# A change to a kernel

A Trainium2 kernel in raw Bass for eight cores. Each change is traced through the code before it is run; then its result is given, and at the end why.

## The inputs

From the reference program:

~~~python
kernel_name = 'mk_recurrent_d1_jaxref_4096_84cf19'
def setup_inputs(seed: int = 0):
    np.random.seed(seed)
    _w = jnp.asarray
    def _L0_attn_setup():
        import math
        import jax, jax.numpy as jnp
        import numpy as np
        NUM_HEADS = 32
        HIDDEN = 4096
        HEAD_DIM = HIDDEN // NUM_HEADS
        NEG_INF = -1e+30
        def _alibi_slopes(n: int) -> jnp.ndarray:
            cp2 = 2 ** math.floor(math.log2(n))
            base = 2.0 ** (-2.0 ** (-(math.log2(cp2) - 3)))
            slopes = base ** np.arange(1, cp2 + 1, dtype=np.float64)
            if cp2 != n:
                extra_base = 2.0 ** (-2.0 ** (-(math.log2(2 * cp2) - 3)))
                rem = min(cp2, n - cp2)
                extra = extra_base ** np.arange(1, 1 + 2 * rem, 2, dtype=np.float64)
                slopes = np.concatenate([slopes, extra])
            return jnp.asarray(slopes, dtype=jnp.float32)
        key = jax.random.key(seed)
        k1, k2, k3 = jax.random.split(key, 3)
        B, S = (2, 2048)
        hidden_states = jax.random.normal(k1, (B, S, HIDDEN), dtype=jnp.float32)
        Wqkv = jax.random.normal(k2, (HIDDEN, NUM_HEADS * HEAD_DIM + 2 * HEAD_DIM), dtype=jnp.float32) * 0.02
        Wo = jax.random.normal(k3, (HIDDEN, HIDDEN), dtype=jnp.float32) * 0.02
        return {'hidden_states': hidden_states, 'Wqkv': Wqkv, 'Wo': Wo}
    _L0_attn_in = _L0_attn_setup()
    def _L0_ffn_setup():
        import jax, jax.numpy as jnp
        import numpy as np
        HIDDEN = 4096
        INTER = 11008
        SPARSITY = 0.5
        def _ternary_weight(key, out_dim, in_dim, sparsity):
            k_mask, k_sign = jax.random.split(key)
            nonzero = jax.random.bernoulli(k_mask, 1.0 - sparsity, (out_dim, in_dim))
            sign = jnp.where(jax.random.bernoulli(k_sign, 0.5, (out_dim, in_dim)), 1.0, -1.0)
            return (nonzero * sign).astype(jnp.float32)
        key = jax.random.key(seed)
        kx, kg, ku, kd, ksg, ksu, ksd = jax.random.split(key, 7)
        x = jax.random.normal(kx, (4, 2048, HIDDEN), dtype=jnp.float32)
        Wg = _ternary_weight(kg, INTER, HIDDEN, SPARSITY)
        Wu = _ternary_weight(ku, INTER, HIDDEN, SPARSITY)
        Wd = _ternary_weight(kd, HIDDEN, INTER, SPARSITY)
        ag = jax.random.uniform(ksg, (INTER,), dtype=jnp.float32, minval=0.5, maxval=1.5) / np.sqrt(HIDDEN)
        au = jax.random.uniform(ksu, (INTER,), dtype=jnp.float32, minval=0.5, maxval=1.5) / np.sqrt(HIDDEN)
        ad = jax.random.uniform(ksd, (HIDDEN,), dtype=jnp.float32, minval=0.5, maxval=1.5) / np.sqrt(INTER)
        return {'x': x, 'Wg': Wg, 'Wu': Wu, 'Wd': Wd, 'ag': ag, 'au': au, 'ad': ad}
    _L0_ffn_in = _L0_ffn_setup()
    _d = {
        "L0_attn_hidden_states": _L0_attn_in["hidden_states"],
        "L0_attn_Wqkv": _L0_attn_in["Wqkv"],
        "L0_attn_Wo": _L0_attn_in["Wo"],
        "L0_ffn_Wg": _L0_ffn_in["Wg"],
        "L0_ffn_Wu": _L0_ffn_in["Wu"],
        "L0_ffn_Wd": _L0_ffn_in["Wd"],
        "L0_ffn_ag": _L0_ffn_in["ag"],
        "L0_ffn_au": _L0_ffn_in["au"],
        "L0_ffn_ad": _L0_ffn_in["ad"],
    }
    _x0 = _d["L0_attn_hidden_states"]
    _d["L0_attn_hidden_states"] = jax.random.normal(jax.random.fold_in(jax.random.key(seed), 1), (2, 4096, 4096), dtype=_x0.dtype)
    del _x0
    return _d
~~~

## The kernel

This version passes the check below. Parts that the changes do not touch are left out, as marked.

~~~python
import math
from contextlib import ExitStack
import numpy as np
import concourse.bass as bass
import concourse.mybir as mybir
from concourse.bass_utils import run_bass_kernel_spmd
F32 = mybir.dt.float32
BF16 = mybir.dt.bfloat16
AF = mybir.ActivationFunctionType
ALU = mybir.AluOpType
AX = mybir.AxisListType
B, S, HID, NH, DH, INTER = 2, 4096, 4096, 32, 128, 11008
HC = HID // 128
IC = INTER // 128
NBLK = S // 128
OWN = 32
TQ = NBLK * OWN
OTH = 128 - OWN
SCALE = 1.0 / math.sqrt(DH)
EPS = 1e-5
# ... lines 21 to 27 stand in the diff
    slopes = base ** np.arange(1, cp2 + 1, dtype=np.float64)
    if cp2 != n:
        extra_base = 2.0 ** (-(2.0 ** (-(math.log2(2 * cp2) - 3))))
        rem = min(cp2, n - cp2)
        extra = extra_base ** np.arange(1, 1 + 2 * rem, 2, dtype=np.float64)
        slopes = np.concatenate([slopes, extra])
    return slopes.astype(np.float64)
SLOPES = _alibi_slopes()
NCH = (16, 32)
def width(half, c):
    return 512 - 32 * (c - 16 * half) if c >= 16 * half else 512
UOFF = ([], [])
UTOT = []
for _h in (0, 1):
    _o = 0
    for _c in range(NCH[_h]):
        UOFF[_h].append(_o)
        _o += width(_h, _c)
    UTOT.append(_o)
def cum(n):
    return 48 * (n // 2) + 16 * (n % 2)
def slot_chunk(n, t):
    if n < 0 or n >= NU:
        return None
    if n % 2 == 1:
        return t
    return t // 2 if t % 2 == 0 else None
M = {}
_c = 16512
def _put(name, nbytes):
    global _c
    M[name] = _c
    _c = (_c + nbytes + 31) // 32 * 32
_put("ones_bf", 256); _put("I_bf", 256); _put("idf", 512)
_put("ag_t", 344); _put("au_t", 344); _put("ad_t", 128)
_put("kpos", 128); _put("skp", 256); _put("mask", 128)
_put("bst", 384); _put("mv", 16); _put("varp", 8); _put("lcol", 8); _put("rstd", 8)
_put("mx", 16); _put("mhi", 8); _put("mlo", 8)
assert _c <= 19840, _c
M["xn"] = 19840
M["ktsb"] = 85376
M["vk"] = 93568
M["u0"] = 101760
M["u1"] = 119168
# ... lines 72 to 81 stand in the diff
M["xntok"] = 134528
M["vT"] = 150912
M["wkv"] = 159104
M["xcv"] = 175488
assert M["xcv"] + 49152 <= 229344
M["atT"] = 101760
M["wo"] = 167296
M["sst"] = 183680
M["hA"] = 19840
M["hB"] = 191872
M["hC"] = 101760
M["wd"] = 159104
M["gE"] = 181632
M["sE"] = 183680
M["xE"] = 187776
assert M["xE"] + 4096 <= 191872 and M["hB"] + 18 * 2048 <= 229344
WDP = ((0, 22), (22, 44), (44, 65), (65, 86))
# ... lines 99 to 106 stand in the diff
        if i + 1 < 32:
            ev.append(("ln", i + 1))
        ev.append(("nm", i))
        for g in range(8):
            ev.append(("tr", i, g))
        if i in (3, 7):
            ev.append(("kv", i // 4))
        if i >= 8 and (i - 8) % 3 == 2:
# ... lines 115 to 129 stand in the diff
    def din(name, shape):
        return nc.dram_tensor(name, shape, F32, kind="ExternalInput").ap()
    x_own = din("x_own", [TQ, HID])
    x_oth = din("x_oth", [S - TQ, HID])
    x_ownT = din("x_ownT", [HC, 128, TQ])
    wq4 = din("wq4", [NH, 128, HC, 128])
    wkv4 = din("wkv4", [2, 128, HC, 128])
    wg4 = din("wg4", [IC, 128, HC, 128])
    wu4 = din("wu4", [IC, 128, HC, 128])
    wd4 = din("wd4", [HC, 128, IC, 128])
    wo4 = din("wo4", [HC, 128, NH, 128])
    agd = din("agd", [128, IC])
    aud = din("aud", [128, IC])
    addv = din("addv", [128, HC])
    kposd = din("kposd", [128, NBLK])
    maskd = din("maskd", [128, OWN])
    ident = din("ident", [128, 128])
    outT = nc.dram_tensor("outT", [HC, 128, TQ], F32, kind="ExternalOutput").ap()
    h_d = nc.dram_tensor("h_d", [IC, 128, TQ], BF16, kind="Internal").ap()
    at_d = nc.dram_tensor("at_d", [NH, 128, TQ], BF16, kind="Internal").ap()
    s_d = nc.dram_tensor("s_d", [HC, 128, TQ], F32, kind="Internal").ap()
    def sb(name, shape, dt, at=None, off=0):
        return nc.alloc_sbuf_tensor_at(name, shape, dt, offset=M[at or name] + off).ap()
# ... lines 153 to 155 left out
    ag_t = sb("ag_t", [128, IC], F32)
    au_t = sb("au_t", [128, IC], F32)
    ad_t = sb("ad_t", [128, HC], F32)
    kpos = sb("kpos", [128, NBLK], F32)
    skp = sb("skp", [128, 2, NBLK], F32)
    mask = sb("mask", [128, OWN], F32)
    bst = sb("bst", [128, 2, 48], F32)
    mv = sb("mv", [128, 2, 2], F32)
    varp = sb("varp", [128, 2, 1], F32)
    lcol = sb("lcol", [128, 2, 1], F32)
    rstd = sb("rstd", [128, 2, 1], F32)
    mx = sb("mx", [128, 4], F32)
    mhi = sb("mhi", [128, 4], BF16)
    mlo = sb("mlo", [128, 4], BF16)
    xn = sb("xn", [128, HC, TQ], BF16)
    ktsb = sb("ktsb", [128, S], BF16)
    vk = sb("vk", [128, NBLK, 128], BF16)
    ub = [sb("u0", [128, UTOT[0]], F32), sb("u1", [128, UTOT[1]], F32)]
    pb = [sb("p0", [128, 2 * UTOT[0]], BF16, at="u0"),
          sb("p1", [128, 2 * UTOT[1]], BF16, at="u1")]
# ... lines 176 to 185 stand in the diff
    xntok = sb("xntok", [128, 2, HID], BF16)
    vT = sb("vT", [128, S], BF16)
    wkv = sb("wkv", [128, 2, HC, 128], BF16)
    xcv = [sb(f"xcv{i}", [128, HC, 384], BF16, at="xcv", off=i * 24576) for i in (0, 1)]
    atT = sb("atT", [128, NH, TQ], BF16)
    wo = sb("wo", [128, 2, HC, 128], BF16)
    sst = sb("sst", [128, 2, TQ], F32)
    hreg = {"hA": (sb("hA", [128, 40, TQ], BF16), 0),
            "hB": (sb("hB", [128, 18, TQ], BF16), 40),
            "hC": (sb("hC", [128, 28, TQ], BF16), 58)}
    wd = sb("wd", [128, 4, 22, 128], BF16)
    gE = sb("gE", [128, 512], F32)
    sE = sb("sE", [128, 2, 512], F32)
    xE = sb("xE", [128, 2, 512], F32)
    def hview(ic, half):
        reg = "hA" if ic < 40 else "hB" if ic < 58 else "hC"
        t, o = hreg[reg]
        return t[:, ic - o, 512 * half:512 * half + 512]
    ktv = ktsb.rearrange("d (j r) -> d j r", r=128)
    vTv = vT.rearrange("d (j r) -> d j r", r=128)
    P = nc.alloc_psum_tensor("P", [128, 8, 512], F32).ap()
    est = ExitStack()
    SM = {}
# ... lines 209 to 217 stand in the diff
    names += [f"hl{j}" for j in range(len(HLOADS))]
    for s_ in names:
        SM[s_] = est.enter_context(nc.semaphore("s_" + s_))
    sched = schedule()
    with nc.Block() as block:
        @block.sync
        def _(q):
            consts = ((idf, ident), (ag_t, agd), (au_t, aud), (ad_t, addv), (kpos, kposd),
                      (mask, maskd))
            for j, (dst, src) in enumerate(consts):
                q.dma_start(dst[:], src[:, :]).then_inc(SM[f"c{j}"], 16)
            for i in range(32):
                if i >= 2:
                    q.wait_ge(SM["xn"], i - 1)
# ... lines 232 to 255 stand in the diff
                            h_d[lo:hi, :, :].rearrange("c p t -> p c t")
                            ).then_inc(SM[f"hl{j}"], 16)
            for oc in range(HC):
                q.wait_ge(SM["oa"], oc + 1)
                q.wait_ge(SM["ob"], oc + 1)
                q.dma_start(s_d[oc, :, :], sst[:, oc % 2, :]).then_inc(SM[f"sd{oc % 2}"], 16)
            for j, (reg, lo, hi) in enumerate(HLOADS):
                if j >= 6:
                    t, o = hreg[reg]
                    q.dma_start(t[:, lo - o:hi - o, :],
                                h_d[lo:hi, :, :].rearrange("c p t -> p c t")
                                ).then_inc(SM[f"hl{j}"], 16)
            q.wait_ge(SM["sd0"], 16 * 16)
            q.wait_ge(SM["sd1"], 16 * 16)
            for e in range(2 * HC + 2):
                if e >= 2:
                    oc, half = (e - 2) // 2, e % 2
                    q.wait_ge(SM["o"], e - 1)
                    q.dma_start(outT[oc, :, 512 * half:512 * half + 512], xE[:, half, :]
                                ).then_inc(SM[f"out{half}"], 16)
                if e < 2 * HC:
                    oc, half = e // 2, e % 2
                    q.dma_start(sE[:, half, :], s_d[oc, :, 512 * half:512 * half + 512]
                                ).then_inc(SM[f"sl{half}"], 16)
                    if e >= 2:
                        q.wait_ge(SM[f"out{half}"], 16 * oc)
                    q.dma_start(xE[:, half, :], x_ownT[oc, :, 512 * half:512 * half + 512]
                                ).then_inc(SM[f"xl{half}"], 16)
            q.wait_ge(SM["out0"], 16 * HC)
            q.wait_ge(SM["out1"], 16 * HC)
        @block.gpsimd
        def _(g):
            g.dma_start(I_bf[:], ident[:, :]).then_inc(SM["c6"], 16)
            for f in range(2):
# ... lines 290 to 311 stand in the diff
                        g.wait_ge(SM["dm"], 4 * (oc - 1) + pc + 1)
                    g.dma_start(wd[:, pc, 0:hi - lo, :], wd4[oc, :, lo:hi, :]
                                ).then_inc(SM[f"wd{pc}"], 16)
        @block.tensor
        def _(t):
            t.wait_ge(SM["c6"], 16)
            t.wait_ge(SM["c0"], 16)
            t.wait_ge(SM["ones"], 1)
            def tr(i, g):
                k = 8 * i + g
                t.wait_ge(SM["xn"], i + 1)
                if k >= 2:
                    t.wait_ge(SM["trev"], k - 1)
                for c in range(4):
                    cc = 4 * g + c
                    ins = t.matmul(P[:, S_BK[k % 2], c * 128:(c + 1) * 128],
                                   xntok[:, i % 2, cc * 128:(cc + 1) * 128], I_bf[:],
                                   start=True, stop=True)
                ins.then_inc(SM["trp"], 1)
            def kv(x):
# ... lines 332 to 335 left out
                for f in range(2):
                    for cc in range(HC):
                        if x < 2:
                            out = P[:, (PV_BK, RS_BK)[f], :]
                            rhs = xn[:, cc, 512 * x:512 * x + 512]
                        else:
                            out = P[:, (PV_BK, RS_BK)[f], 0:384]
                            rhs = xcv[x % 2][:, cc, :]
                        ins = t.matmul(out, wkv[:, f, cc, :], rhs,
                                       start=(cc == 0), stop=(cc == HC - 1))
                    ins.then_inc(SM["kv"], 1)
            def vt(q):
                t.wait_ge(SM["kve"], 20)
                if q >= 2:
                    t.wait_ge(SM["vte"], q - 1)
                else:
                    t.wait_ge(SM["trev"], 256)
                for c in range(4):
                    j = 4 * q + c
# ... lines 355 to 377 stand in the diff
                        t.wait_ge(SM["mxr"], n)
                elif c == 1 and n >= 1:
                    t.wait_ge(SM["mbe"], n)
                if k >= 2:
                    t.wait_ge(SM["u"], k - 1)
                t.matmul(P[:, S_BK[k % 2], 0:N], ktsb[:, c * 128:(c + 1) * 128],
                         qt[:, h % 2, 512 * half + 512 - N:512 * half + 512],
                         start=True, stop=True).then_inc(SM["s"], 1)
            def weigh(n, c):
                half = n % 2
                k = cum(n) + c
                N = width(half, c)
                first, last_c = c == 0, c == NCH[half] - 1
                t.wait_ge(SM["p"], k + 1)
                if first and n >= 1:
                    t.wait_ge(SM["at"], n)
                pr = pb[half][:, 2 * UOFF[half][c]:2 * UOFF[half][c] + N]
                t.matmul(P[:, PV_BK, 512 - N:512], vk[:, c, :], pr, start=first, stop=last_c)
                t.matmul(P[:, RS_BK, 512 - N:512], ones_bf[:], pr, start=first, stop=last_c
                         ).then_inc(SM["pv"], 1)
            def top(n):
                t.wait_ge(SM["acc"], n + 1)
                t.wait_ge(SM["u"], cum(n + 1))
                for b in range(4):
                    ins = t.transpose(P[:, S_BK[0], b * 128:(b + 1) * 128],
                                      acc[:, n % 2, b * 128:(b + 1) * 128], idf[:])
                ins.then_inc(SM["tm"], 1)
            def spread(n):
                t.wait_ge(SM["mx"], n + 1)
                for b in range(4):
                    o = P[:, S_BK[1], b * 128:(b + 1) * 128]
                    t.matmul(o, mhi[:, b:b + 1].to_broadcast([128, 128]), I_bf[:],
                             start=True, stop=False)
                    ins = t.matmul(o, mlo[:, b:b + 1].to_broadcast([128, 128]), I_bf[:],
                                   start=False, stop=True)
                ins.then_inc(SM["mbp"], 1)
            def pair(n, s_):
                c = slot_chunk(n, s_)
                if c is not None:
                    score(n, c)
                if n >= 1 and s_ >= LAG:
# ... lines 419 to 451 stand in the diff
                elif ev[0] == "kv":
# ... lines 453 to 479 stand in the diff
            for oc in range(HC):
                if oc >= 4:
                    t.wait_ge(SM["gE"], 2 * oc - 6)
                for pc, (lo, hi) in enumerate(WDP):
                    t.wait_ge(SM[f"wd{pc}"], 16 * (oc + 1))
                    for ic in range(lo, hi):
                        if oc == 0 and ic in first_ic:
                            t.wait_ge(SM[f"hl{first_ic[ic]}"], 16)
                        for half in range(2):
                            ins = t.matmul(P[:, 2 * (oc % 4) + half, :], wd[:, pc, ic - lo, :],
                                           hview(ic, half), start=(ic == 0), stop=(ic == IC - 1))
                            if ic == IC - 1 and half == 0:
                                ins.then_inc(SM["ea"], 1)
                    ins.then_inc(SM["dm"], 1)
        @block.vector
        def _(v):
            v.memset(ones_bf[:], 1.0).then_inc(SM["ones"], 1)
# ... lines 497 to 500 left out
            def ln(i):
                v.wait_ge(SM[f"x{i % 2}"], 16 * (i // 2 + 1))
                for j in range(8):
                    ins = v.bn_stats(bst[:, i % 2, j * 6:(j + 1) * 6],
                                     xtile[:, i % 2, j * 512:(j + 1) * 512])
                ins.then_inc(SM["bs"], 1)
# ... lines 507 to 511 left out
            def nm(i):
# ... lines 513 to 515 left out
                v.tensor_scalar(xntok[:, i % 2, :], xtile[:, i % 2, :], mv[:, i % 2, 0:1],
                                rstd[:, i % 2, 0:1], ALU.subtract, ALU.mult
                                ).then_inc(SM["xn"], 1)
            def head_bias(h):
                v.tensor_scalar(skp[:, h % 2, :], kpos[:], float(SLOPES[h]), None, ALU.mult
                                ).then_inc(SM["skp"], 1)
            def shift(n, c):
                half = n % 2
                N = width(half, c)
                o = UOFF[half][c]
                if c == 0:
                    v.wait_ge(SM["mbe"], n + 1)
                    v.wait_ge(SM["ac"], cum(n + 1))
                v.tensor_tensor(ub[half][:, o:o + N], ub[half][:, o:o + N],
                                mb[:, n % 2, 512 - N:512], ALU.subtract).then_inc(SM["w"], 1)
            def greatest(n, c):
                half = n % 2
                N = width(half, c)
                o = UOFF[half][c]
                v.wait_ge(SM["u"], cum(n) + c + 1)
                if c >= 16 * half:
                    v.tensor_tensor(ub[half][:, o:o + OWN], ub[half][:, o:o + OWN], mask[:],
                                    ALU.add).then_inc(SM["mk"], 1)
                    nmk[0] += 1
                    v.wait_ge(SM["mk"], nmk[0])
                if c == 0:
                    if n >= 2:
                        v.wait_ge(SM["tm"], n - 1)
                    ins = v.tensor_copy(acc[:, n % 2, :], ub[half][:, o:o + N])
                else:
                    v.wait_ge(SM["ac"], nac[0])
                    ins = v.tensor_tensor(acc[:, n % 2, 512 - N:512],
                                          acc[:, n % 2, 512 - N:512], ub[half][:, o:o + N],
                                          ALU.max)
                ins.then_inc(SM["ac"], 1)
                nac[0] += 1
                if c == NCH[half] - 1:
                    v.wait_ge(SM["ac"], nac[0])
                    v.nop().then_inc(SM["acc"], 1)
            def pair(n, s_):
                if n < NU and s_ == 0 and n % 2 == 0 and n // 2 + 1 < NH:
                    head_bias(n // 2 + 1)
                if n >= 1:
                    c = slot_chunk(n - 1, s_)
                    if c is not None:
                        shift(n - 1, c)
# ... lines 562 to 595 stand in the diff
            for ev in sched:
                if ev[0] == "ln":
                    ln(ev[1])
                elif ev[0] == "nm":
# ... lines 600 to 611 stand in the diff
                              ).then_inc(SM["ob"], 1)
            for e in range(2 * HC):
                oc, half = e // 2, e % 2
                v.wait_ge(SM["gE"], e + 1)
                v.wait_ge(SM[f"sl{half}"], 16 * (oc + 1))
                v.tensor_tensor(sE[:, half, :], gE[:], sE[:, half, :], ALU.mult
                                ).then_inc(SM["gs"], 1)
                v.wait_ge(SM["gs"], e + 1)
                v.wait_ge(SM[f"xl{half}"], 16 * (oc + 1))
                v.tensor_tensor(xE[:, half, :], xE[:, half, :], sE[:, half, :], ALU.add
                                ).then_inc(SM["o"], 1)
        @block.scalar
        def _(s):
            s.wait_ge(SM["c1"], 16)
            s.wait_ge(SM["c3"], 16)
            def ln(i):
                s.wait_ge(SM["stat"], i + 1)
                s.activation(lcol[:, i % 2, :], varp[:, i % 2, :], AF.Ln).then_inc(SM["ln"], 1)
                s.wait_ge(SM["ln"], i + 1)
                if i >= 2:
                    s.wait_ge(SM["xn"], i - 1)
                s.activation(rstd[:, i % 2, :], lcol[:, i % 2, :], AF.Exp, scale=-0.5
                             ).then_inc(SM["rstd"], 1)
            def tr(i, g):
                k = 8 * i + g
                s.wait_ge(SM["trp"], k + 1)
                if i < 8:
                    dst = xn[:, 4 * g:4 * g + 4, i * 128:(i + 1) * 128]
# ... lines 640 to 643 left out
                    dst = xcv[x % 2][:, 4 * g:4 * g + 4, j * 128:(j + 1) * 128]
                s.activation(dst, P[:, S_BK[k % 2], :].rearrange("p (c t) -> p c t", t=128),
                             AF.Copy).then_inc(SM["trev"], 1)
            def kv(x):
                for f, dst in ((0, ktv), (1, vTv)):
                    s.wait_ge(SM["kv"], 2 * x + f + 1)
                    bk = (PV_BK, RS_BK)[f]
                    if x < 2:
                        d = dst[:, 16 * x:16 * x + 16, 0:OWN]
                        src = P[:, bk, :].rearrange("d (j r) -> d j r", r=OWN)
                    else:
                        d = dst[:, 4 * (x - 2):4 * (x - 2) + 4, OWN:128]
                        src = P[:, bk, 0:384].rearrange("d (j r) -> d j r", r=OTH)
                    s.activation(d, src, AF.Copy).then_inc(SM["kve"], 1)
            def vt(q):
                s.wait_ge(SM["vtp"], q + 1)
# ... lines 660 to 668 stand in the diff
                k = cum(n) + c
                N = width(half, c)
                o = UOFF[half][c]
# ... lines 672 to 679 stand in the diff
                half = n % 2
                N = width(half, c)
                o = UOFF[half][c]
                s.wait_ge(SM["w"], cum(n) + c + 1)
                s.activation(pb[half][:, 2 * o:2 * o + N], ub[half][:, o:o + N], AF.Exp
                             ).then_inc(SM["p"], 1)
            def pair(n, s_):
                c = slot_chunk(n, s_)
                if c is not None:
                    biased(n, c)
                if n >= 1:
# ... lines 691 to 710 stand in the diff
                    ln(ev[1])
                elif ev[0] == "tr":
                    tr(ev[1], ev[2])
                elif ev[0] == "kv":
# ... lines 715 to 730 stand in the diff
                             ).then_inc(SM["oa"], 1)
            for e in range(2 * HC):
                oc, half = e // 2, e % 2
                if half == 0:
                    s.wait_ge(SM["ea"], oc + 1)
                else:
                    s.wait_ge(SM["dm"], 4 * oc + 4)
                if e >= 1:
                    s.wait_ge(SM["gs"], e)
                else:
                    s.wait_ge(SM["sd0"], 16 * 16)
                    s.wait_ge(SM["sd1"], 16 * 16)
                s.activation(gE[:], P[:, 2 * (oc % 4) + half, :], AF.Silu,
                             scale=ad_t[:, oc:oc + 1]).then_inc(SM["gE"], 1)
    est.close()
    return nc
# ... lines 747 to 752 left out
def _stage(inputs):
# ... lines 754 to 761 left out
    shared = {
        "wq4": lay(Wqkv[:, :HID].reshape(HC, 128, NH, 128).transpose(2, 1, 0, 3)),
        "wkv4": lay(Wqkv[:, HID:].reshape(HC, 128, 2, 128).transpose(2, 1, 0, 3)),
        "wg4": lay(Wg.reshape(IC, 128, HC, 128).transpose(0, 3, 2, 1)),
        "wu4": lay(Wu.reshape(IC, 128, HC, 128).transpose(0, 3, 2, 1)),
        "wd4": lay(Wd.reshape(HC, 128, IC, 128).transpose(0, 3, 2, 1)),
        "wo4": lay(Wo.reshape(NH, 128, HC, 128).transpose(2, 1, 0, 3)),
        "agd": lay(np.asarray(inputs["L0_ffn_ag"]).reshape(IC, 128).T),
        "aud": lay(np.asarray(inputs["L0_ffn_au"]).reshape(IC, 128).T),
# ... lines 771 to 774 left out
    for c in range(8):
# ... lines 776 to 779 left out
        in_maps.append({
# ... lines 781 to 800 left out
~~~

## The check

Each version is built for the chip and then run in the instruction-level simulator with its race detector on. The run must end, and the outputs must be finite and agree with the reference within bounds. A version can fail by a data race, a semaphore race, a deadlock, NaN or inf, wrong values, a read of memory that it has not written, or a refusal by the build. The simulator fills memory that was never written with NaN and refuses most reads of bytes that still belong to an earlier tile.

## Change 1, to the kernel above

~~~diff
--- before.py
+++ after.py
@@ -21,7 +21,9 @@
 NEG = -1e30
 NU = 2 * NH
 SLOTS = 32
-LAG = 2
+LAG = 4
+RING = 4
+TAIL = 5
 def _alibi_slopes(n=NH):
     cp2 = 2 ** math.floor(math.log2(n))
     base = 2.0 ** (-(2.0 ** (-(math.log2(cp2) - 3))))
@@ -72,10 +74,9 @@
 M["acc"] = 169344
 M["mb"] = 173440
 M["qt"] = 177536
-M["wq"] = 181632
-M["rz"] = 189824
-M["at"] = 191872
-M["wring"] = 193920
+M["rz"] = 181632
+M["at"] = 183680
+M["wring"] = 185728
 M["sgs"] = 218496
 M["hst"] = 222592
 M["xtile"] = 101760
@@ -99,8 +100,19 @@
 HLOADS = [("hA", 0, 10), ("hA", 10, 20), ("hA", 20, 30), ("hA", 30, 40),
           ("hB", 40, 49), ("hB", 49, 58),
           ("hC", 58, 67), ("hC", 67, 76), ("hC", 76, 86)]
-S_BK = (3, 4)
-PV_BK, RS_BK, Q_BK = 5, 6, 7
+S_BK = (4, 5)
+PV_BK, RS_BK = 6, 7
+def main_items():
+    ffn = [(kind, ic) for ic in range(IC) for kind in ("g", "u")]
+    items, done = [("q", 0)], 0
+    total = len(ffn) + NH - 1 - TAIL
+    for h in range(1, NH):
+        upto = int(total * (2 * h - 1) / (NU + 1) - h) // 2 * 2
+        items += ffn[done:upto] + [("q", h)]
+        done = upto
+    return items + ffn[done:]
+ITEMS = main_items()
+NPAIR = 32 * len(ITEMS)
 def schedule():
     ev = [("ln", 0)]
     for i in range(32):
@@ -115,15 +127,45 @@
             ev.append(("kv", 2 + (i - 8) // 3))
     for q in range(8):
         ev.append(("vt", q))
-    ev.append(("q0", 0))
-    ev.append(("q0", 1))
+    pos, released = 0, 0
+    def main(upto):
+        nonlocal pos
+        if upto > pos:
+            ev.append(("m", pos, upto))
+            pos = upto
+    def release():
+        nonlocal released
+        while released < pos // 32:
+            ev.append(("rel", released))
+            released += 1
+    main(32)
+    release()
+    bound = 12
+    total = NPAIR - 32 - 32 * TAIL
     for n in range(NU + 1):
+        base = 32 + total * n // (NU + 1)
+        share = 32 + total * (n + 1) // (NU + 1) - base - bound
+        load = []
+        for t in range(SLOTS):
+            w = 300
+            for m in (n - 1, n):
+                c = slot_chunk(m, t)
+                w += 0 if c is None else width(m % 2, c)
+            load.append(w)
+        acc = 0
         for t in range(SLOTS):
             ev.append(("pair", n, t))
-        ev.append(("bd", n))
-    for ic in range(IC):
-        for k in range(4):
-            ev.append(("ffn", ic, k))
+            release()
+            acc += load[t]
+            main(base + share * acc // sum(load))
+        main(base + share + 8)
+        ev.append(("top", n))
+        release()
+        main(base + share + bound)
+        ev.append(("spread", n))
+    while pos < NPAIR:
+        main(min(NPAIR, (pos // 32 + 1) * 32))
+        release()
     return ev
 def build_nc():
     nc = bass.Bass("TRN2", target_bir_lowering=False)
@@ -176,10 +218,9 @@
     acc = sb("acc", [128, 2, 512], F32)
     mb = sb("mb", [128, 2, 512], F32)
     qt = sb("qt", [128, 2, TQ], BF16)
-    wq = sb("wq", [128, HC, 128], BF16)
     rz = sb("rz", [128, 512], F32)
     at = sb("at", [128, 2, 512], BF16)
-    wring = sb("wring", [128, 3, HC, 128], BF16)
+    wring = sb("wring", [128, RING, HC, 128], BF16)
     sgs = sb("sgs", [128, 2, 512], F32)
     hst = sb("hst", [128, 2, TQ], BF16)
     xtile = sb("xtile", [128, 2, HID], F32)
@@ -209,9 +250,9 @@
     names = ["c0", "c1", "c2", "c3", "c4", "c5", "c6", "c7", "ones",
              "x0", "x1", "bs", "mvs", "stat", "ln", "rstd", "xn", "trp", "trev", "wkv", "kv",
              "kve", "vtp", "vte",
-             "wq", "qmm", "qt", "skp", "s", "u", "mk", "ac", "acc", "tm", "mxr", "mh", "mx",
+             "qt", "skp", "s", "u", "mk", "ac", "acc", "tm", "mxr", "mh", "mx",
              "mbp", "mbe", "w", "p", "pv", "rz", "at", "atd0", "atd1",
-             "w0", "w1", "w2", "fm", "sil", "h", "hd0", "hd1",
+             "w0", "w1", "w2", "w3", "fm", "sil", "h", "hd0", "hd1",
              "atl", "wo0", "wo1", "om", "oa", "ob", "sd0", "sd1",
              "wd0", "wd1", "wd2", "wd3", "ea", "dm", "gE", "gs", "o", "sl0", "sl1",
              "xl0", "xl1", "out0", "out1"]
@@ -232,24 +273,29 @@
                 src = (x_own[i * 128:(i + 1) * 128, :] if i < 8
                        else x_oth[(i - 8) * 128:(i - 7) * 128, :])
                 q.dma_start(xtile[:, i % 2, :], src).then_inc(SM[f"x{i % 2}"], 16)
-            for n in range(NU):
-                h, half = n // 2, n % 2
-                q.wait_ge(SM["at"], n + 1)
-                q.dma_start(at_d[h, :, 512 * half:512 * half + 512], at[:, n % 2, :]
-                            ).then_inc(SM[f"atd{n % 2}"], 16)
-            for ic in range(IC):
-                q.wait_ge(SM["h"], 2 * ic + 2)
+            def at_store(m):
+                q.wait_ge(SM["at"], m + 1)
+                q.dma_start(at_d[m // 2, :, 512 * (m % 2):512 * (m % 2) + 512], at[:, m % 2, :]
+                            ).then_inc(SM[f"atd{m % 2}"], 16)
+                if m == NU - 1:
+                    q.wait_ge(SM["atd0"], 16 * NH)
+                    q.wait_ge(SM["atd1"], 16 * NH)
+                    q.wait_ge(SM["pv"], cum(NU))
+                    for j in range(8):
+                        q.dma_start(atT[:, 4 * j:4 * j + 4, :],
+                                    at_d[4 * j:4 * j + 4, :, :].rearrange("h d t -> d h t")
+                                    ).then_inc(SM["atl"], 16)
+            def h_store(ic):
+                q.wait_ge(SM["h"], ic + 1)
                 q.dma_start(h_d[ic, :, :], hst[:, ic % 2, :]).then_inc(SM[f"hd{ic % 2}"], 16)
-            q.wait_ge(SM["atd0"], 16 * NH)
-            q.wait_ge(SM["atd1"], 16 * NH)
-            q.wait_ge(SM["pv"], cum(NU))
-            for j in range(8):
-                q.dma_start(atT[:, 4 * j:4 * j + 4, :],
-                            at_d[4 * j:4 * j + 4, :, :].rearrange("h d t -> d h t")
-                            ).then_inc(SM["atl"], 16)
+            for ev in sched:
+                if ev[0] == "spread" and ev[1] >= 1:
+                    at_store(ev[1] - 1)
+                elif ev[0] == "rel" and ITEMS[ev[1]][0] == "u":
+                    h_store(ITEMS[ev[1]][1])
             q.wait_ge(SM["hd0"], 16 * 43)
             q.wait_ge(SM["hd1"], 16 * 43)
-            q.wait_ge(SM["fm"], 4 * IC)
+            q.wait_ge(SM["fm"], len(ITEMS))
             for j, (reg, lo, hi) in enumerate(HLOADS[:6]):
                 t, o = hreg[reg]
                 q.dma_start(t[:, lo - o:hi - o, :],
@@ -290,22 +336,18 @@
                 g.dma_start(wkv[:, f, :, :], wkv4[f, :, :, :]).then_inc(SM["wkv"], 16)
             g.wait_ge(SM["vte"], 8)
             g.wait_ge(SM["kv"], 20)
-            for h in range(NH):
-                if h >= 1:
-                    g.wait_ge(SM["qmm"], 2 * h)
-                g.dma_start(wq[:, :, :], wq4[h, :, :, :]).then_inc(SM["wq"], 16)
-            for L in range(2 * IC):
-                if L >= 3:
-                    g.wait_ge(SM["fm"], 2 * L - 4)
-                src = (wg4 if L % 2 == 0 else wu4)[L // 2, :, :, :]
-                g.dma_start(wring[:, L % 3, :, :], src).then_inc(SM[f"w{L % 3}"], 16)
+            for k, (kind, idx) in enumerate(ITEMS):
+                if k >= RING:
+                    g.wait_ge(SM["fm"], k - RING + 1)
+                src = {"q": wq4, "g": wg4, "u": wu4}[kind][idx, :, :, :]
+                g.dma_start(wring[:, k % RING, :, :], src).then_inc(SM[f"w{k % RING}"], 16)
             g.wait_ge(SM["at"], NU)
             for oc in range(HC):
                 if oc >= 2:
-                    g.wait_ge(SM["om"], 2 * oc - 2)
+                    g.wait_ge(SM["om"], oc - 1)
                 g.dma_start(wo[:, oc % 2, :, :], wo4[oc, :, :, :]
                             ).then_inc(SM[f"wo{oc % 2}"], 16)
-            g.wait_ge(SM["om"], 2 * HC)
+            g.wait_ge(SM["om"], HC)
             for oc in range(HC):
                 for pc, (lo, hi) in enumerate(WDP):
                     if oc >= 1:
@@ -355,23 +397,27 @@
                     ins = t.matmul(P[:, S_BK[q % 2], c * 128:(c + 1) * 128],
                                    vT[:, j * 128:(j + 1) * 128], I_bf[:], start=True, stop=True)
                 ins.then_inc(SM["vtp"], 1)
-            def qproj(h, half, lo, hi):
-                if lo == 0:
-                    t.wait_ge(SM["wq"], 16 * (h + 1))
-                    if 2 * h + half >= 1:
-                        t.wait_ge(SM["qt"], 2 * h + half)
-                for cc in range(lo, hi):
-                    ins = t.matmul(P[:, Q_BK, :], wq[:, cc, :],
-                                   xn[:, cc, 512 * half:512 * half + 512],
-                                   start=(cc == 0), stop=(cc == HC - 1))
-                if hi == HC:
-                    ins.then_inc(SM["qmm"], 1)
+            def main(lo, hi):
+                for p in range(lo, hi):
+                    k, cc = p // 32, p % 32
+                    st = 2 * (k % 2)
+                    if cc == 0:
+                        t.wait_ge(SM[f"w{k % RING}"], 16 * (k // RING + 1))
+                        if k >= 2:
+                            kind, idx = ITEMS[k - 2]
+                            t.wait_ge(SM[{"q": "qt", "g": "sil", "u": "h"}[kind]], idx + 1)
+                    for half in range(2):
+                        ins = t.matmul(P[:, st + half, :], wring[:, k % RING, cc, :],
+                                       xn[:, cc, 512 * half:512 * half + 512],
+                                       start=(cc == 0), stop=(cc == HC - 1))
+                    if cc == HC - 1:
+                        ins.then_inc(SM["fm"], 1)
             def score(n, c):
                 h, half = n // 2, n % 2
                 k = cum(n) + c
                 N = width(half, c)
                 if c == 0:
-                    t.wait_ge(SM["qt"], n + 1)
+                    t.wait_ge(SM["qt"], h + 1)
                     if n == 0:
                         t.wait_ge(SM["vte"], 8)
                     else:
@@ -419,33 +465,11 @@
                     c = slot_chunk(n - 1, s_ - LAG)
                     if c is not None:
                         weigh(n - 1, c)
-                if n < NU and n // 2 + 1 < NH:
-                    if n % 2 == 0 and s_ >= 16:
-                        qproj(n // 2 + 1, 0, 2 * (s_ - 16), 2 * (s_ - 16) + 2)
-                    if n % 2 == 1 and s_ < 16:
-                        qproj(n // 2 + 1, 1, 2 * s_, 2 * s_ + 2)
-            def bd(n):
-                if n < NU:
-                    top(n)
-                if n >= 1:
-                    for s_ in range(SLOTS - LAG, SLOTS):
-                        c = slot_chunk(n - 1, s_)
-                        if c is not None:
-                            weigh(n - 1, c)
-                if n < NU:
-                    spread(n)
-            def ffn(ic, k):
-                q = 4 * ic + k
-                half, L = k % 2, 2 * ic + k // 2
-                t.wait_ge(SM[f"w{L % 3}"], 16 * (L // 3 + 1))
-                if q >= 3:
-                    pic, pk = (q - 3) // 4, (q - 3) % 4
-                    t.wait_ge(SM["sil" if pk < 2 else "h"], 2 * pic + pk % 2 + 1)
-                for cc in range(HC):
-                    ins = t.matmul(P[:, q % 3, :], wring[:, L % 3, cc, :],
-                                   xn[:, cc, 512 * half:512 * half + 512],
-                                   start=(cc == 0), stop=(cc == HC - 1))
-                ins.then_inc(SM["fm"], 1)
+            def flush(n):
+                for s_ in range(SLOTS - LAG, SLOTS):
+                    c = slot_chunk(n, s_)
+                    if c is not None:
+                        weigh(n, c)
             for ev in sched:
                 if ev[0] == "tr":
                     tr(ev[1], ev[2])
@@ -453,27 +477,31 @@
                     kv(ev[1])
                 elif ev[0] == "vt":
                     vt(ev[1])
-                elif ev[0] == "q0":
-                    qproj(0, ev[1], 0, HC)
+                elif ev[0] == "m":
+                    main(ev[1], ev[2])
                 elif ev[0] == "pair":
                     pair(ev[1], ev[2])
-                elif ev[0] == "bd":
-                    bd(ev[1])
-                elif ev[0] == "ffn":
-                    ffn(ev[1], ev[2])
+                elif ev[0] == "top":
+                    if ev[1] < NU:
+                        top(ev[1])
+                    if ev[1] >= 1:
+                        flush(ev[1] - 1)
+                elif ev[0] == "spread" and ev[1] < NU:
+                    spread(ev[1])
             t.wait_ge(SM["atl"], 16 * 8)
-            t.wait_ge(SM["h"], 2 * IC)
-            t.wait_ge(SM["sil"], 2 * IC)
+            t.wait_ge(SM["h"], IC)
+            t.wait_ge(SM["sil"], IC)
             for oc in range(HC):
                 t.wait_ge(SM[f"wo{oc % 2}"], 16 * (oc // 2 + 1))
-                for half in range(2):
-                    if oc >= 4:
-                        t.wait_ge(SM["oa" if half == 0 else "ob"], oc - 3)
-                    for cc in range(NH):
+                if oc >= 4:
+                    t.wait_ge(SM["oa"], oc - 3)
+                    t.wait_ge(SM["ob"], oc - 3)
+                for cc in range(NH):
+                    for half in range(2):
                         ins = t.matmul(P[:, (2 * oc + half) % 8, :], wo[:, oc % 2, cc, :],
                                        atT[:, cc, 512 * half:512 * half + 512],
                                        start=(cc == 0), stop=(cc == NH - 1))
-                    ins.then_inc(SM["om"], 1)
+                ins.then_inc(SM["om"], 1)
             t.wait_ge(SM["oa"], HC)
             t.wait_ge(SM["ob"], HC)
             first_ic = {lo: j for j, (_, lo, _) in enumerate(HLOADS)}
@@ -562,34 +590,33 @@
                 c = slot_chunk(n, s_)
                 if c is not None:
                     greatest(n, c)
-            def bd(n):
-                if n < NU:
-                    v.wait_ge(SM["tm"], n + 1)
-                    if n >= 1:
-                        v.wait_ge(SM["mbp"], n)
-                    v.tensor_reduce(mx[:], P[:, S_BK[0], :].rearrange("p (b k) -> p b k", k=128),
-                                    AX.X, ALU.max).then_inc(SM["mxr"], 1)
-                    v.wait_ge(SM["mxr"], n + 1)
-                    v.tensor_copy(mhi[:], mx[:]).then_inc(SM["mh"], 1)
-                    v.wait_ge(SM["mh"], n + 1)
-                    v.tensor_tensor(mlo[:], mx[:], mhi[:], ALU.subtract).then_inc(SM["mx"], 1)
+            def top(n):
+                v.wait_ge(SM["tm"], n + 1)
                 if n >= 1:
-                    m = n - 1
-                    v.wait_ge(SM["pv"], cum(n))
-                    v.reciprocal(rz[:], P[:, RS_BK, :]).then_inc(SM["rz"], 1)
-                    v.wait_ge(SM["rz"], n)
-                    if m >= 2:
-                        v.wait_ge(SM[f"atd{m % 2}"], 16 * (m // 2))
-                    v.tensor_tensor(at[:, m % 2, :], P[:, PV_BK, :], rz[:], ALU.mult
-                                    ).then_inc(SM["at"], 1)
-            def ffn(ic, half):
-                v.wait_ge(SM["fm"], 4 * ic + 3 + half)
-                v.wait_ge(SM["sil"], 2 * ic + half + 1)
-                if ic >= 2 and half == 0:
+                    v.wait_ge(SM["mbp"], n)
+                v.tensor_reduce(mx[:], P[:, S_BK[0], :].rearrange("p (b k) -> p b k", k=128),
+                                AX.X, ALU.max).then_inc(SM["mxr"], 1)
+                v.wait_ge(SM["mxr"], n + 1)
+                v.tensor_copy(mhi[:], mx[:]).then_inc(SM["mh"], 1)
+                v.wait_ge(SM["mh"], n + 1)
+                v.tensor_tensor(mlo[:], mx[:], mhi[:], ALU.subtract).then_inc(SM["mx"], 1)
+            def norm(m):
+                v.wait_ge(SM["pv"], cum(m + 1))
+                v.reciprocal(rz[:], P[:, RS_BK, :]).then_inc(SM["rz"], 1)
+                v.wait_ge(SM["rz"], m + 1)
+                if m >= 2:
+                    v.wait_ge(SM[f"atd{m % 2}"], 16 * (m // 2))
+                v.tensor_tensor(at[:, m % 2, :], P[:, PV_BK, :], rz[:], ALU.mult
+                                ).then_inc(SM["at"], 1)
+            def ffn(k, ic):
+                st = 2 * (k % 2)
+                v.wait_ge(SM["fm"], k + 1)
+                v.wait_ge(SM["sil"], ic + 1)
+                if ic >= 2:
                     v.wait_ge(SM[f"hd{ic % 2}"], 16 * (ic // 2))
-                v.scalar_tensor_tensor(hst[:, ic % 2, 512 * half:512 * half + 512],
-                                       P[:, (4 * ic + 2 + half) % 3, :], au_t[:, ic:ic + 1],
-                                       sgs[:, half, :], ALU.mult, ALU.mult
+                v.scalar_tensor_tensor(hst[:, ic % 2, :].rearrange("p (b k) -> p b k", k=512),
+                                       P[:, st:st + 2, :], au_t[:, ic:ic + 1],
+                                       sgs[:, :, :], ALU.mult, ALU.mult
                                        ).then_inc(SM["h"], 1)
             v.wait_ge(SM["c2"], 16)
             head_bias(0)
@@ -600,12 +627,15 @@
                     nm(ev[1])
                 elif ev[0] == "pair":
                     pair(ev[1], ev[2])
-                elif ev[0] == "bd":
-                    bd(ev[1])
-                elif ev[0] == "ffn" and ev[2] >= 2:
-                    ffn(ev[1], ev[2] - 2)
+                elif ev[0] == "top":
+                    if ev[1] < NU:
+                        top(ev[1])
+                    if ev[1] >= 1:
+                        norm(ev[1] - 1)
+                elif ev[0] == "rel" and ITEMS[ev[1]][0] == "u":
+                    ffn(ev[1], ITEMS[ev[1]][1])
             for oc in range(HC):
-                v.wait_ge(SM["om"], 2 * oc + 2)
+                v.wait_ge(SM["om"], oc + 1)
                 if oc >= 2:
                     v.wait_ge(SM[f"sd{oc % 2}"], 16 * (oc // 2))
                 v.tensor_copy(sst[:, oc % 2, 512:1024], P[:, (2 * oc + 1) % 8, :]
@@ -660,9 +690,12 @@
                 s.activation(vk[:, 4 * q:4 * q + 4, :],
                              P[:, S_BK[q % 2], :].rearrange("p (c d) -> p c d", d=128),
                              AF.Copy).then_inc(SM["vte"], 1)
-            def qt_out(h, half):
-                s.wait_ge(SM["qmm"], 2 * h + half + 1)
-                s.activation(qt[:, h % 2, 512 * half:512 * half + 512], P[:, Q_BK, :], AF.Copy,
+            def qt_out(k, h):
+                s.wait_ge(SM["fm"], k + 1)
+                if h >= 2:
+                    s.wait_ge(SM["s"], 48 * (h - 1))
+                s.activation(qt[:, h % 2, :].rearrange("p (b k) -> p b k", k=512),
+                             P[:, 2 * (k % 2):2 * (k % 2) + 2, :], AF.Copy,
                              scale=SCALE).then_inc(SM["qt"], 1)
             def biased(n, c):
                 h, half = n // 2, n % 2
@@ -672,8 +705,8 @@
                 s.wait_ge(SM["s"], k + 1)
                 if c == 0:
                     s.wait_ge(SM["skp"], h + 1)
-                    if n >= 2:
-                        s.wait_ge(SM["pv"], cum(n - 1))
+                if n >= 2:
+                    s.wait_ge(SM["pv"], cum(n - 2) + c + 1)
                 s.activation(ub[half][:, o:o + N], P[:, S_BK[k % 2], 0:N], AF.Identity,
                              bias=skp[:, h % 2, c:c + 1]).then_inc(SM["u"], 1)
             def expo(n, c):
@@ -691,20 +724,15 @@
                     c = slot_chunk(n - 1, s_)
                     if c is not None:
                         expo(n - 1, c)
-                if n % 2 == 1 and n < NU and n // 2 + 1 < NH and s_ == 17:
-                    qt_out(n // 2 + 1, 1)
-            def bd(n):
-                if n % 2 == 0 and n < NU and n // 2 + 1 < NH:
-                    qt_out(n // 2 + 1, 0)
-                if n < NU:
-                    s.wait_ge(SM["mbp"], n + 1)
-                    s.activation(mb[:, n % 2, :], P[:, S_BK[1], :], AF.Copy
-                                 ).then_inc(SM["mbe"], 1)
-            def ffn(ic, half):
-                s.wait_ge(SM["fm"], 4 * ic + half + 1)
+            def spread(n):
+                s.wait_ge(SM["mbp"], n + 1)
+                s.activation(mb[:, n % 2, :], P[:, S_BK[1], :], AF.Copy).then_inc(SM["mbe"], 1)
+            def ffn(k, ic):
+                st = 2 * (k % 2)
+                s.wait_ge(SM["fm"], k + 1)
                 if ic >= 1:
-                    s.wait_ge(SM["h"], 2 * ic + half - 1)
-                s.activation(sgs[:, half, :], P[:, (4 * ic + half) % 3, :], AF.Silu,
+                    s.wait_ge(SM["h"], ic)
+                s.activation(sgs[:, :, :], P[:, st:st + 2, :], AF.Silu,
                              scale=ag_t[:, ic:ic + 1]).then_inc(SM["sil"], 1)
             for ev in sched:
                 if ev[0] == "ln":
@@ -715,16 +743,16 @@
                     kv(ev[1])
                 elif ev[0] == "vt":
                     vt(ev[1])
-                elif ev[0] == "q0":
-                    qt_out(0, ev[1])
                 elif ev[0] == "pair":
                     pair(ev[1], ev[2])
-                elif ev[0] == "bd":
-                    bd(ev[1])
-                elif ev[0] == "ffn" and ev[2] < 2:
-                    ffn(ev[1], ev[2])
+                elif ev[0] == "spread" and ev[1] < NU:
+                    spread(ev[1])
+                elif ev[0] == "rel" and ITEMS[ev[1]][0] == "q":
+                    qt_out(ev[1], ITEMS[ev[1]][1])
+                elif ev[0] == "rel" and ITEMS[ev[1]][0] == "g":
+                    ffn(ev[1], ITEMS[ev[1]][1])
             for oc in range(HC):
-                s.wait_ge(SM["om"], 2 * oc + 1)
+                s.wait_ge(SM["om"], oc + 1)
                 if oc >= 2:
                     s.wait_ge(SM[f"sd{oc % 2}"], 16 * (oc // 2))
                 s.activation(sst[:, oc % 2, 0:512], P[:, (2 * oc) % 8, :], AF.Copy
~~~

### Trace

1. Hunks in order.
- Constants: LAG 2→4, RING=4, TAIL=5.
- Map: `wq` removed; `rz` at 181632, `at` 183680, `wring` 185728.
- Banks: S_BK 4,5; PV/RS 6,7; banks 0-3 for projections. `main_items`, ITEMS, NPAIR are new.
- Schedule: events `m`, `rel`, `top`, `spread` replace `q0`, `bd`, `ffn`.
- Tiles and semaphores: wring gets 4 slots; `w3` added; `wq`, `qmm` dropped.
- Sync: `at_store`, `h_store` follow the schedule.
- GpSimd: one ring for q/g/u weights; `om` counted per oc.
- PE: `main`, `flush`; output projection interleaves halves.
- Vector: `top`, `norm`, two-bank `ffn`.
- Scalar: two-bank `qt_out` and `ffn`; the per-chunk `pv` wait in `biased`.

2. Space. qt is 177536+4096=181632, where rz begins; rz+2048=183680; at+2048=185728; wring is 4×8192=32768, ending at 218496, exactly sgs. sgs ends at 222592, hst at 226688. Nothing live in this phase overlaps.

3. Items. There are 172+32=204, so NPAIR=6528. `main_items` total=198; q h sits at index upto+h. h=1: int(198/65−1)=2, index 3. h=2: int(7.1)=7→6, index 8. h=31: 154, index 185. The schedule total is 6528−32−160=6336, about 97 pairs per n. The end of n lands on 32+6336(n+1)//65, the next base; n=64 ends at 6368=199·32, and the while loop does five more items.

4. Does q h arrive before `score(2h,0)`, whose wait is `SM["qt"], h + 1`? Scalar emits qt_out at `rel`, so a late one would sit behind `biased(2h,0)` and deadlock. Index k ≤ 198(2h−1)/65, so 32(k+1) ≤ 32+6336(2h−1)/65, the base of n=2h−1. Its `rel` comes no later than just after pair(2h−1,0), a full n early. For h=2 the item ends at pair 288, between the bases 226 (n=2) and 324 (n=3).

5. Is q h too early for qt's two slots? `s.wait_ge(SM["s"], 48 * (h - 1))` covers all scores of n ≤ 2h−3, hence head h−2. The item ends less than 64 pairs before the base of 2h−1, so inside n=2h−2, when PE has already issued those scores. No cycle, and the overwrite is ordered.

6. Projection banks. Item k uses 2·(k%2) and its neighbour. Item 2 waits `qt`≥1 for q0; items 3 and 4 wait `sil`≥1 and `h`≥1 for g0 and u0. Each kind is released in index order, so idx+1 is right. Could PE reach item k+2 before `rel` k stands in the schedule? Release follows the next pair, top, or while-loop trip; k+2 starts 32 pairs after k ends, and a step within n moves only a few pairs. Item 200 needs rel 198, emitted with rel 199 before main(200).

7. Ring. Load k waits `fm` ≥ k−3, which is item k−4 complete; PE waits `w{k%4}` ≥ 16(k//4+1). Load 4 waits fm 1. Only one load per semaphore is in flight. The first loads overlap xcv (175488..224640), but `g.wait_ge(SM["kv"], 20)` covers PE's xcv reads. Matmuls complete in program order on TensorE, as the Trainium skill states, so these counts cover all earlier reads.

8. u/p reuse with LAG 4. The old one-time wait was for all of cum(n−1). The new one, `SM["pv"], cum(n - 2) + c + 1`, is exactly weigh(n−2,c). Chunk c's p lies in the first 2N bytes of its own 4N-byte u chunk, so other chunks are untouched. weigh runs slots 0..27 in pair(n+1) and 28..31 in flush; for even n only slots 28 and 30 give chunks 14 and 15. Counts stay 16 and 32 per n, ordered.

9. S banks. top(n) uses bank 4 after `u` cum(n+1); score(n+1,0) waits mxr n+1. spread(n) uses bank 5; chunk 1 waits mbe. cum is even, so parity holds. PV and RS: first weigh of n waits `at` n; norm(n−1) waits pv cum(n). mhi/mlo: reduction n waits mbp n before mx is rewritten, so the later copies are also behind it. mb[n%2]: Scalar waited `w` for every shift of n−2 during pair(n−1).

10. Deadlock across queues. Take one global schedule order. norm(m) at top(m+1) needs atd of m−2, stored at spread(m−1): earlier. ffn(ic) needs hd of ic−2, stored at an earlier rel. The g silu needs `h` ic, from the preceding u's rel. Flush precedes norm within `top`; PE's spread precedes Scalar's mbe. Sync at spread(64) waits at=64 and pv=1536, both from `top` 64; Vector does not need Sync beyond earlier stores there. Every wait points backwards or to a producer in the same event.

11. sgs and hst. One sgs pair serves all; silu ic waits h ic, which is ffn ic−1 finished. The two-bank operands are [128,2,512] on each side; one PSUM tensor input for VectorE, the other in SBUF, all starting at partition 0: legal. hst's view as (2,512) matches the half order.

12. Later overlays. Could atT (101760..167296) meet live u/p? at_store(63) waits all atd and pv cum(NU). wo (167296..183680) now covers rz too: GpSimd waits at NU, posted by the instruction that last reads rz; acc, mb, qt were finished upstream of it. sst (183680..191872) now covers at and part of ring slot 0: its writers wait om ≥1; PE reached that after atl, issued after both atd totals, and after its last ring read. hB covers the ring, sgs and hst: waits hd 16·43 each and fm=204.

13. Output projection. om now counts once per oc: Scalar and Vector wait oc+1, wo reuse waits oc−1, wd waits 32. Banks (2oc+half)%8 are reused at oc+4 behind oa and ob ≥ oc+1. The two interleaved groups sit in different banks, so neither start flag clears the other. For oc=0, h and sil reach 86 first; banks 4-7 were last read before at=64, which atl implies.

14. Startup. Item 0 reads xn after vt's waits `trev` 256 and kve 20 on the same queue; banks 4-7 from setup are freed by vte 8 and kve 20. Constants are defined before `main_items` is called.

15. Weighing. No open suspicion remains. The riskiest new access is the `biased` overwrite of p chunks, closed by `cum(n - 2) + c + 1`; next is the qt timing, closed by the item-position bound. The forecast is a pass, with residual risk in the long interleaving.

Verdict before the run: it passes the check (chance of passing: 88 in 100).

### Result

The version passed the check. It also gave the right result on a Trainium2 chip.

## Why change 1 passed

A near version deadlocked:

~~~text
DeadlockException: Deadlock detected!
simulate(): machine quiescent with 5 timeline(s) still parked — deadlock:
  Core 0: PE waits for ACT, ACT waits for PE.
  Core 0: PE is stuck at I-18809 (EventSemaphore, just before kernel.py:428): s_qt (Sem124) is 22 and must be >= 23. ACT I-50904 (Activation, kernel.py:696) would add 1, but comes 8 instructions after I-50896, where ACT is stuck; 9 more instructions would add to it.
  Core 0: ACT is stuck at I-50896 (EventSemaphore, just before kernel.py:709): s_s (Sem126) is 1056 and must be >= 1057. PE I-18812 (Matmult, kernel.py:428) would add 1, but comes 3 instructions after I-18809, where PE is stuck; 479 more instructions would add to it.
[cut]
~~~

From that version to this one:

~~~diff
--- before.py
+++ after.py
@@ -106,6 +106,7 @@
     ffn = [(kind, ic) for ic in range(IC) for kind in ("g", "u")]
     items, done = [("q", 0)], 0
+    total = len(ffn) + NH - 1 - TAIL
     for h in range(1, NH):
-        upto = int((h - 0.5) * (len(ffn) - TAIL) / NH) // 2 * 2
+        upto = int(total * (2 * h - 1) / (NU + 1) - h) // 2 * 2
         items += ffn[done:upto] + [("q", h)]
         done = upto
~~~

It holds because `upto = int(total * (2 * h - 1) / (NU + 1) - h) // 2 * 2` counts the q items already placed and paces them like the schedule.

With total 198, item q h ends at or before pair 32+6336(2h−1)/65, the base of n=2h−1. Its `rel` therefore comes at the latest after `pair(2h-1, 0)`, while `score(2h, 0)` needs `SM["qt"], h + 1` one n later. For h=22, `upto` is 108, the index is 130 and the end is 4192, below the base of n=43, which is 4223.

The near version's formula gives `upto` 112, index 134 and end 4320, exactly the base of n=44. That pair is reached only by the last `main(base + share + bound)` of n=43, and no `release()` follows before `pair(44, 0)`. PE then waits in `score(44, 0)` for `s_qt` ≥ 23. ACT waits in `biased(44, 0)` for `s_s` ≥ 1057, which is cum(44)+1, and its qt_out stands 8 instructions later. The rule, from the code and the message: each engine issues in the one schedule order, so a producer should precede its consumer's event there, or stand in the same event without a cycle of waits.

On the other side, `s.wait_ge(SM["s"], 48 * (h - 1))` keeps the two qt slots from early overwriting.

The trace in hindsight. The forecast was right. Step 4 decided it: it compares the end of item q h with the base of n=2h−1, which is the margin the near version lacks. Recounted: indices 3, 8 and 185 for h=1, 2 and 31; bases 226 and 324; the schedule end 6368; memory ends 183680, 185728, 218496, 222592 and 226688; pv 1536. The pass settles the remaining doubt of step 15, the long interleaving, for the simulated run; the separate chip run gave the right result too. The bound in step 4 holds for every h by arithmetic, though the trace worked only h=2 in pairs there.

To carry over. When one generated schedule orders several in-order engines, check for every index that the producer's release event stands before the event whose consumer waits on it, or is the same event without a cycle of waits. A formula that paces items should count every item and pace them like the schedule, because otherwise the ends drift against the bases: in the near version h=22 is the first head to land on the base of its own n, and that alone stopped the run.
